# A change to a kernel

A Trainium2 kernel in raw Bass. Each change is traced through the code before it is run; then its result is given, and at the end why.

## The inputs

From the reference program:

~~~python
kernel_name = 'mk_metaformer_d1_conv_nchw1024_r2_adc235'
~~~

The reference program's inputs, by name, type and shape:

~~~text
x: float32 [4, 512, 24, 24]
L0_conv_global_token: float32 [1, 1, 128]
L0_conv_in_proj_w: float32 [512, 128]
L0_conv_conv_w: float32 [256, 4]
L0_conv_conv_b: float32 [256]
L0_conv_x_proj_w: float32 [40, 256]
L0_conv_dt_proj_w: float32 [256, 8]
L0_conv_dt_proj_b: float32 [256]
L0_conv_A_log: float32 [256, 16]
L0_conv_D: float32 [256]
L0_conv_out_proj_w: float32 [128, 256]
L0_ffn_memory_tokens: float32 [256, 128, 512]
L0_ffn_memory_router: float32 [512, 256]
~~~

## The kernel

This version passes the check below. Parts that the changes do not touch are left out, as marked.

~~~python
from contextlib import ExitStack
import concourse.bass as bass
from concourse import mybir
from concourse.bass import ds
F32 = mybir.dt.float32
BF16 = mybir.dt.bfloat16
U32 = mybir.dt.uint32
ACT = mybir.ActivationFunctionType
ALU = mybir.AluOpType
P = 128
BATCH, DIM, HH, WW = 4, 512, 24, 24
Q = DIM // P
HALVES = 2
NS = 16
RANK = 8
TAPS = 4
HIST = TAPS - 1
ROWS = 4
CHUNKS = HH // ROWS
TOK = ROWS * WW
T = TOK * Q
UNITS = CHUNKS * BATCH
SLOT = HIST + T
TOPK = 8
MEM, MT = 256, 128
BC = 2 * NS
PARTS = 3
DTROW = PARTS * BC
XROWS = DTROW + RANK
XP_M = XROWS
NEG_LIMIT = -44.0
EXP_LIMIT = 1.0e19
EPS_C, EPS_T = 1e-6, 1e-5
LOG_C, LOG_D, LOG_G, LOG_H = 0.34222454, 1.83313539, 0.33814541, 1.75319741 ** 2
# ... lines 35 to 45 stand in the diff
    return POOL_STATES.index(n)
def build(nc, x, tok, w_in, conv_w, conv_b, xp_w, dt_w, dt_b, a_log, dvec, op_w, mem, router, out):
    ctx = ExitStack()
    with ctx:
        def sb(name, shape, dt=F32):
            return ctx.enter_context(nc.sbuf_tensor(name, shape, dt))
# ... lines 52 to 65 stand in the diff
        XC = sb("XC", [P, Q, TOK]); SQ = sb("SQ", [P, Q, TOK])
        LNV = sb("LNV", [P, TOK]); RSTD = sb("RSTD", [P, TOK])
        XC2 = sb("XC2", [P, Q, TOK]); SQ2 = sb("SQ2", [P, Q, TOK])
        LNV2 = sb("LNV2", [P, TOK]); RSTD2 = sb("RSTD2", [P, TOK])
        GATES = sb("GATES", [P, 4 * HALVES * T])
        SG, SE, SR, SS = (GATES[:, i * HALVES * T:(i + 1) * HALVES * T].rearrange("p (h t) -> p h t", h=HALVES)
# ... lines 72 to 75 left out
        PT = sb("PT", [DTROW, 2, T], BF16)
        PART = sb("PART", [DTROW, T], BF16)
        LESS = sb("LESS", [DTROW, PARTS - 1, DTROW], BF16)
        XDT0 = sb("XDT0", [P, 1])
        XDT = sb("XDT", [P, T])
        WT = sb("WT", [P, HALVES, TAPS, P])
        WZT = sb("WZT", [P, HALVES, P])
        XPT = sb("XPT", [P, HALVES, XP_M])
        DTW = sb("DTW", [P, HALVES, P])
# ... lines 85 to 92 stand in the diff
        LOGB = sb("LOGB", [P, 2])
        WNAT = SCAN[:, 0:512].rearrange("p (k c) -> p k c", k=4)
# ... lines 95 to 100 left out
        TL = SCAN[:, 2312:2314]; TR = SCAN[:, 2576:2578]; TS = SCAN[:, 2578:2580]; TDT = SCAN[:, 2314:2316]; TDU = SCAN[:, 2316:2318]
        UB = SCAN[:, 2320:2576].rearrange("p (k c) -> p k c", k=2)
# ... lines 103 to 109 stand in the diff
        x0s = small[:, 16:32].rearrange("p (q b) -> p q b", q=Q)
        r0 = small[:, 32:36]
        WBC = small[:, 40:72]
# ... lines 113 to 119 left out
        SCO = XC[0:BATCH, :, :].rearrange("p q t -> p (q t)")[:, 0:MEM]
        IDX = sb("IDX", [BATCH, TOPK], U32)
# ... lines 122 to 128 stand in the diff
        w_loaded = sem("w_loaded"); wc_loaded = sem("wc_loaded"); x_loaded = sem("x_loaded")
        x_first = [sem(f"x_first{b}") for b in range(BATCH)]
        ffn_loaded = sem("ffn_loaded")
        const_ready = sem("const_ready")
        zeroed = sem("zeroed"); ident_ready = sem("ident_ready"); sel_ready = sem("sel_ready")
        less_set = sem("less_set")
        set_pe = sem("set_pe"); set_act = sem("set_act"); set_dve = sem("set_dve")
        mean_ready = sem("mean_ready"); xc_ready = sem("xc_ready"); sq_ready = sem("sq_ready")
        var_ready = sem("var_ready"); ln_done = sem("ln_done"); rstd_ready = sem("rstd_ready")
        xn_part = sem("xn_part"); xn_ready = sem("xn_ready")
        conv_ready = sem("conv_ready"); clamped = sem("clamped"); sg_chain = sem("sg_chain")
        sg_ready = sem("sg_ready"); u_ready = sem("u_ready"); xp_ready = sem("xp_ready")
        hi_ready = sem("hi_ready"); res_ready = sem("res_ready"); res2_ready = sem("res2_ready"); mid_ready = sem("mid_ready")
        parts_ready = sem("parts_ready"); dtp_ready = sem("dtp_ready"); sp_chain = sem("sp_chain")
# ... lines 143 to 149 stand in the diff
        sgz_ready = sem("sgz_ready"); gz_ready = sem("gz_ready"); v_ready = sem("v_ready")
        op_ready = sem("op_ready"); x2_ready = sem("x2_ready")
        mean2_ready = sem("mean2_ready"); xc2_ready = sem("xc2_ready"); sq2_ready = sem("sq2_ready")
        var2_ready = sem("var2_ready"); ln2_done = sem("ln2_done"); rstd2_ready = sem("rstd2_ready")
        xh2_done = sem("xh2_done"); out_ready = sem("out_ready"); stored = sem("stored")
# ... lines 155 to 161 stand in the diff
        WEIGH = {(COMB, 0): 0, (COMB, 2): 1, (COMB, 7): 2, (COMB, 14): 3}
        MIX = {(COMB, 1): 0, (COMB, 4): 1, (COMB, 12): 2, (COMB + 1, 0): 3}
# ... lines 164 to 172 left out
        def by_row_parity(ap_qt, r1):
            return ap_qt[:, 2 * r1:2 * r1 + 2, :].rearrange("p r (h w) -> p h w r", w=WW)
        def seq_rows(ap_t, r1):
            return ap_t.rearrange("p (h r w s) -> p h r w s", h=ROWS, r=2, w=WW)[:, :, r1]
        def over_q(ap):
            return ap.unsqueeze(1).broadcast_to([P, Q, TOK])
        def over_halves(ap):
            return ap.unsqueeze(1).broadcast_to([P, HALVES, T])
        def at(J, unit):
            return isinstance(J, int) and J == unit
        def positive(eng, s, v):
            if isinstance(v, int) and v <= 0:
                return
            assert isinstance(v, int) or v.min_val > 0
            eng.wait_ge(s, v)
        def run_units(eng, step, before_conv=None, before_front=None, first_main=None):
            def unit(J, par, main=True, front=True, back=True, conv=True, norm=True):
# ... lines 190 to 212 left out
        def _(sp):
# ... lines 214 to 216 left out
            sp.dma_start(CW[:, :, :], conv_w.rearrange("(k e) t -> e k t", e=P)).then_inc(wc_loaded, 16)
            sp.dma_start(WNAT, w_in.rearrange("(k e) c -> e k c", e=P)).then_inc(wc_loaded, 16)
            sp.dma_start(Xc[:, 0, 0], xv[0, :, 0]).then_inc(x_first[0], 16)
            sp.dma_start(OPNAT, op_w).then_inc(w_loaded, 16)
# ... lines 221 to 227 stand in the diff
                         dt_w.rearrange("(k e) r -> e k r", e=P)).then_inc(w_loaded, 16)
            sp.dma_start(DTNAT[:, :, XROWS:XROWS + 1],
                         dt_b.rearrange("(k e r) -> e k r", e=P, r=1), allow_slow_non_contiguous=True).then_inc(w_loaded, 16)
            for b in range(1, BATCH):
                sp.dma_start(Xc[:, 0, b], xv[0, :, b]).then_inc(x_first[b], 16)
            for c in range(1, CHUNKS):
                for b in range(BATCH):
                    sp.dma_start(Xc[:, c, b], xv[c, :, b]).then_inc(x_loaded, 16)
            def write_rows(f, p):
                sp.wait_ge(hi_ready, f + 1)
# ... lines 238 to 250 stand in the diff
                             unit_seq(k).rearrange("p (q t) -> p q t", q=Q)).then_inc(stored, 16)
            def spread(J, par, front=True):
                load_c(J, par, 1)
                if front:
                    write_rows(J + 1, 1 - par)
# ... lines 256 to 261 stand in the diff
                for k in range(TOPK):
                    m = sp.value_load(IDX[b:b + 1, k:k + 1], min_val=0, max_val=MEM - 1)
                    sp.dma_start(G[b % 2][:, k], mem[ds(m, 1)].rearrange("a t d -> (a t) d"))\
                        .then_inc(g_loaded[b], 16)
            def store_routed(b):
                sp.wait_ge(comb_done, b + 1)
                for c in range(2):
                    sp.dma_start(ov[c, b], unit_seq(c * BATCH + b).rearrange("p (q t) -> p q t", q=Q))\
                        .then_inc(stored, 16)
# ... lines 271 to 276 stand in the diff
                    spread(c * BATCH + b + 1, 1 - b % 2)
                    store(c, b, c * BATCH + b)
            sp.dma_start(RW, router.rearrange("(p q) m -> p q m", q=Q)).then_inc(ffn_loaded, 16)
# ... lines 280 to 282 left out
            sp.wait_ge(idx_ready, 1)
            sp.wait_ge(stored, 16 * (UNITS - 3))
            gather(0)
            store(CHUNKS - 1, 1, UNITS - 3)
# ... lines 287 to 295 stand in the diff
            store_routed(1)
            store(CHUNKS - 1, 2, UNITS - 2)
# ... lines 298 to 300 left out
            sp.wait_ge(stored, 16 * (UNITS + 2 * BATCH))
        @block.gpsimd
        def _(pool):
            pool.memset(DTNAT, 0.0).then_inc(zeroed, 1)
            pool.memset(MEANW[:, :], 1.0 / DIM).then_inc(const_ready, 1)
            pool.memset(IDENT[:, :], 0.0).then_inc(zeroed, 1)
# ... lines 307 to 311 left out
            pool.affine_select(out=IDENT[:, :], in_=IDENT[:, :], compare_op=ALU.not_equal, fill=1.0,
                               base=0, pattern=[[-1, P]], channel_multiplier=1).then_inc(ident_ready, 1)
            pool.memset(XDT0[:, :], 1.0).then_inc(const_ready, 1)
            pool.memset(XDT[:, :], 1.0).then_inc(const_ready, 1)
            pool.memset(ONE4[:, :], 1.0).then_inc(const_ready, 1)
            for b in range(BATCH):
                pool.memset(XN[:, b * SLOT:b * SLOT + HIST - 1], 0.0).then_inc(const_ready, 1)
            pool.wait_ge(w_loaded, 16 * N_WLOADS)
# ... lines 320 to 330 stand in the diff
                fp = kp = 1 - par
                if back and s == 1:
                    pool.wait_ge(sgz_ready, k + 1)
                    pool.tensor_tensor(GZ[:, :, :], GZ[:, :, :], SGZ[:, :, :], ALU.mult).then_inc(gz_ready, 1)
                if main and (s > 0 or prev) or (s == 0 and prev):
                    n1 = (s - 1) % NS
# ... lines 337 to 362 stand in the diff
                        .then_inc(xh2_done, 1)
                if back and s == 14:
# ... lines 365 to 381 stand in the diff
            act.preload_act_table_set("natural_log_exp_and_others")
            act.wait_ge(const_ready, 7)
            def weights():
                act.wait_ge(w_loaded, 16 * N_WLOADS)
                act.activation(A[:, :, :], AE[:, :, :], ACT.Exp).then_inc(set_act, 1)
                act.activation(NCB[:, :], CB_[:, :], ACT.Copy, scale=-1.0)
                act.wait_ge(set_act, 1)
                act.activation(A[:, :, :], A[:, :, :], ACT.Copy, scale=-1.0).then_inc(set_act, 1)
# ... lines 390 to 395 left out
                for h in range(HALVES):
# ... lines 397 to 399 left out
                    act.activation(XPT[:, h, DTROW:XROWS], xp[:, 0:RANK], ACT.Copy)
                    last = act.activation(DTW[DTROW:XROWS + 1, h], PP[DTROW:XROWS + 1, 1, 128 + h * P:256 + h * P],
                                          ACT.Copy)
# ... lines 403 to 409 stand in the diff
                fp = kp = 1 - par
                if conv and s == 15:
                    act.wait_ge(conv_ready, 2 * (J + 2) + 1)
                    positive(act, u_ready, J + 2)
                    act.activation(SG[:, 0], PP[:, 0, 0:T], ACT.Exp, bias=NCB[:, 0:1], scale=-1.0)
                if front and s == 0:
                    act.wait_ge(conv_ready, 2 * f + 2)
# ... lines 417 to 427 stand in the diff
                    act.activation(SS[:, :, :], SR[:, :, :], ACT.Square, bias=LOGB[:, 1:2]).then_inc(r2_ready, 1)
# ... lines 429 to 437 stand in the diff
                    else:
# ... lines 439 to 445 stand in the diff
                    grp = (s // GRP - 1) % GRP
                    unit = J if s > 1 else J - 1
                    act.wait_ge(scan_done, 2 * (N - 1))
# ... lines 449 to 452 left out
                if at(J, -1) and s == 1:
                    act.wait_ge(set_dve, 3)
                    act.activation(TSG, TUC, ACT.Exp, scale=-1.0).then_inc(set_act, 1)
                if at(J, -1) and s == 2:
# ... lines 457 to 459 left out
                    act.activation(TSG, TSG, ACT.Exp, scale=-1.0).then_inc(set_act, 1)
                if at(J, -1) and s == 4:
                    act.wait_ge(set_pe, 4)
                    act.activation(XDT0[DTROW:XROWS, :], DA[DTROW:XROWS, 0, 8:9], ACT.Copy).then_inc(set_act, 1)
                if at(J, -1) and s == 8:
                    act.wait_ge(set_pe, 5)
                    act.activation(TL, DA[:, 0, 40:42], ACT.Abs).then_inc(set_act, 1)
                if at(J, -1) and s == 9:
                    act.wait_ge(set_act, 9)
                    act.activation(TL, TL, ACT.Exp, scale=-1.0).then_inc(set_act, 1)
                    act.wait_ge(set_act, 10)
                    act.activation(TR, TL, ACT.Ln, bias=LOGB[:, 0:1], scale=1.0 / LOG_C).then_inc(set_act, 1)
                    act.wait_ge(set_act, 11)
                    act.activation(TR, TR, ACT.Exp, scale=-1.0).then_inc(set_act, 1)
                if at(J, -1) and s == 12:
                    act.wait_ge(set_dve, 6)
                    act.activation(TR, TL, ACT.Square, scale=1.0 / LOG_C).then_inc(set_act, 1)
# ... lines 477 to 479 left out
                    act.wait_ge(clamped, f + 1)
                    act.activation(SG[:, :, :], SG[:, :, :], ACT.Ln, bias=1.0).then_inc(sg_chain, 1)
# ... lines 482 to 499 stand in the diff
                    act.wait_ge(z_ready, J + 1)
                    positive(act, gz_ready, J)
                    act.activation(SGZ[:, :, :], PPT, ACT.Exp, scale=-1.0).then_inc(sgz_chain, 1)
                    positive(act, v_ready, J)
                    act.activation(GZ[:, :, :], PPT, ACT.Copy).then_inc(z_clamped, 1)
# ... lines 505 to 507 left out
                if back and s == 12:
# ... lines 509 to 512 left out
                    act.activation(RSTD2[:, :], LNV2[:, :], ACT.Exp, scale=-0.5).then_inc(rstd2_ready, 1)
# ... lines 514 to 516 left out
                if at(J, ROUTE) and s == 12:
                    act.wait_ge(f_pe, 2)
                    act.activation(r0, PP[:, 1, 0:BATCH], ACT.Ln, bias=EPST[:, 0:1]).then_inc(f_act, 1)
                    act.wait_ge(f_act, 2)
                    act.activation(r0, r0, ACT.Exp, scale=-0.5).then_inc(f_act, 1)
                if (J, s) in WEIGH:
# ... lines 523 to 526 left out
                    for kk in range(TOPK):
                        last = act.activation(WI[:, b % 3, kk], IDENT[:, :], ACT.Copy,
                                              scale=WBC[:, b * TOPK + kk:b * TOPK + kk + 1])
                    last.then_inc(w_spread, 1)
                if (J, s) in MIXED:
# ... lines 532 to 535 left out
                    act.activation(MIXT, comb_bank(b).rearrange("p (c q) -> p q c", q=Q), ACT.Copy).then_inc(mix_copied, 1)
                if at(J, ROUTE + 1) and s == 12:
                    act.wait_ge(f_dve, 5)
                    act.activation(WEX, TOP, ACT.Exp, bias=NMX, accum_out=WSUM).then_inc(f_act, 1)
# ... lines 540 to 543 left out
                if norm and s == 12:
# ... lines 545 to 548 left out
                    act.activation(RSTD[:, :], LNV[:, :], ACT.Exp, scale=-0.5).then_inc(rstd_ready, 1)
                if main and s == 14:
                    act.wait_ge(ez_clamped, J + 1)
                    act.activation(SGZ[:, :, :], SGZ[:, :, :], ACT.Ln, bias=1.0).then_inc(sgz_chain, 1)
                if main and s == 15:
# ... lines 554 to 560 stand in the diff
            run_units(act, step, before_conv=weights, first_main=first_main)
        @block.tensor
        def _(pe):
            pe.wait_ge(const_ready, 1)
            def weights():
                pe.wait_ge(ident_ready, 1)
                pe.wait_ge(set_dve, 1)
# ... lines 568 to 571 left out
                pe.wait_ge(w_loaded, 16 * N_WLOADS)
                pe.wait_ge(ln_done, 1)
                for h in range(HALVES):
                    pe.transpose(PP[:, 0, h * P:(h + 1) * P], WNAT[:, HALVES + h], IDENT[:, :])
                    pe.transpose(PP[:, 0, 256 + h * P:256 + (h + 1) * P], OPNAT[:, h * P:(h + 1) * P], IDENT[:, :])
                    pe.transpose(PP[:, 1, h * 40:h * 40 + 40], XPNAT[:, h * P:(h + 1) * P], IDENT[0:40, 0:40])
# ... lines 578 to 605 stand in the diff
                if at(J, -2) and s == 13:
                    for h in range(HALVES):
                        last = pe.matmul(DA[:, 0, h:h + 1], WT[:, h, TAPS - 1], TKC, start=True, stop=True)
                    last.then_inc(set_pe, 1)
                if at(J, -1) and s == 3:
                    pe.wait_ge(set_dve, 5)
# ... lines 612 to 616 left out
                if at(J, -1) and s == 7:
                    pe.wait_ge(set_act, 8)
                    for h in range(HALVES):
                        last = pe.matmul(DA[:, 0, 40 + h:41 + h], DTW[DTROW:XROWS + 1, h],
                                         XDT0[DTROW:XROWS + 1, :], start=True, stop=True, tile_position=(DTROW, 0))
                    last.then_inc(set_pe, 1)
# ... lines 623 to 629 stand in the diff
                    if front:
                        pe.wait_ge(u_ready, f + 1)
# ... lines 632 to 634 left out
                if back and s == 9:
                    pe.wait_ge(x2_ready, k + 1)
                    if front:
                        pe.wait_ge(relu_done, f + 1)
# ... lines 639 to 662 left out
                if (J, s) in MIX:
# ... lines 664 to 667 left out
                    if b == 2:
                        pe.wait_ge(z_clamped, UNITS)
# ... lines 670 to 698 left out
                if norm and s == 9:
                    if isinstance(g, int) and g < BATCH:
                        pe.wait_ge(x_first[g], 16)
                    else:
                        pe.wait_ge(x_loaded, 16 * (UNITS - BATCH))
                    if front:
                        pe.wait_ge(relu_done, f + 1)
# ... lines 706 to 723 left out
                if conv and s >= 13:
                    if s == 13:
                        pe.wait_ge(xn_ready, J + 3)
# ... lines 727 to 730 left out
                        elif front:
                            pe.wait_ge(relu_done, f + 1)
# ... lines 733 to 742 left out
                            last.then_inc(conv_ready, 1)
                if front and s == 4:
# ... lines 745 to 763 stand in the diff
            def first_main():
# ... lines 765 to 771 stand in the diff
            dve.wait_ge(wc_loaded, 32)
            for h in range(HALVES):
                for k in range(TAPS):
                    last = dve.tensor_scalar(WSC[:, h * TAPS + k], WNAT[:, h], CW[:, h, k:k + 1], None, ALU.mult)
            last.then_inc(set_dve, 1)
            def weights():
                dve.wait_ge(w_loaded, 16 * N_WLOADS)
# ... lines 779 to 784 stand in the diff
                    rows = slice(part * BC, (part + 1) * BC)
                    for step in range(part):
                        last = dve.tensor_scalar(LESS[rows, step], IDENT[rows, 0:DTROW], -1.0, None, ALU.mult)
                last.then_inc(less_set, 1)
            X0v = X[:, 0:BATCH * T].rearrange("p (b q t) -> p q b t", b=BATCH, q=Q)[:, :, :, 0]
            def add_routed(b):
# ... lines 791 to 796 left out
                dve.tensor_tensor(o1[:, :, 0:rest], unit_x(BATCH + b)[:, :, 0:rest], ps[:, :, TOK - 1:MT], ALU.add)\
                    .then_inc(comb_done, 1)
# ... lines 799 to 806 stand in the diff
                fp = kp = 1 - par
                if back and s == LAG:
                    dve.wait_ge(ysum_done, NS * (k + 1))
                    dve.wait_ge(gz_ready, k + 1)
                    positive(dve, op_ready, k)
                    dve.tensor_tensor(VV[:, :, :], Yp[:, :, 0:T], GZ[:, :, :], ALU.mult).then_inc(v_ready, 1)
                if main:
# ... lines 814 to 820 stand in the diff
                    positive(dve, out_ready, k)
                    dve.tensor_tensor(XC2[:, :, :], unit_x(k), over_q(STAT2), ALU.subtract).then_inc(xc2_ready, 1)
                if norm and s == 10:
# ... lines 824 to 830 stand in the diff
                if front and s == 3:
                    dve.wait_ge(sg_ready, f + 1)
# ... lines 833 to 836 left out
                if main:
                    if s in POOL_STATES:
                        dve.wait_ge(dbu_pool, NPOOL * J + pool_index(s) + 1)
                    else:
                        dve.wait_ge(dbu_dve, NDVE * J + dve_index(s) + 1)
                    dve.wait_ge(car_saved, 4 * J + s // GRP + 1)
                    for h in range(HALVES):
                        dve.wait_ge(da_ready, 2 * N + h + 1)
                        dve.tensor_tensor_scan(HB[:, s % HRING, h], DA[:, h, 0:T], HB[:, s % HRING, h],
                                               CAR[:, ds(J * NS * HALVES + s * HALVES + h, 1)],
                                               ALU.mult, ALU.add).then_inc(scan_done, 1)
                if at(J, -1) and s == 0:
                    dve.wait_ge(set_pe, 3)
                    dve.tensor_tensor(TUC, DA[:, 0, 0:2], CB_[:, :], ALU.add).then_inc(set_dve, 1)
                    dve.wait_ge(set_dve, 2)
                    dve.tensor_scalar(TUC, TUC, NEG_LIMIT, None, ALU.max).then_inc(set_dve, 1)
                if at(J, -1) and s == 3:
                    dve.wait_ge(set_act, 7)
                    dve.tensor_tensor(TU, TUC, TSG, ALU.mult).then_inc(set_dve, 1)
                    dve.wait_ge(set_dve, 4)
                    dve.tensor_copy(UB, TU.unsqueeze(2).broadcast_to([P, HALVES, P])).then_inc(set_dve, 1)
                if at(J, -1) and s == 10:
                    dve.wait_ge(set_act, 12)
                    dve.tensor_tensor(TL, TL, TR, ALU.mult).then_inc(set_dve, 1)
                if at(J, -1) and s == 13:
                    dve.wait_ge(set_act, 14)
                    dve.scalar_tensor_tensor(out=TL, in0=TR, scalar=LOG_D, in1=TL, op0=ALU.add, op1=ALU.mult)\
                        .then_inc(set_dve, 1)
                    dve.wait_ge(set_dve, 7)
                    dve.scalar_tensor_tensor(out=TL, in0=TS, scalar=LOG_H, in1=TL, op0=ALU.add, op1=ALU.mult)\
                        .then_inc(set_dve, 1)
                    dve.wait_ge(set_dve, 8)
                    dve.scalar_tensor_tensor(out=TDT, in0=DA[:, 0, 40:42], scalar=0.0, in1=TL, op0=ALU.max,
# ... lines 870 to 879 stand in the diff
                                                                                      b=BATCH - 1),
                                    CAR[:, 0:NS * HALVES].unsqueeze(1).broadcast_to([P, BATCH - 1, NS * HALVES]))\
# ... lines 882 to 890 left out
                if at(J, ROUTE + 1) and s == 10:
                    dve.wait_ge(f_pe, 3)
                    dve.tensor_copy(SCO, PP[0:BATCH, 1, 0:MEM]).then_inc(f_dve, 1)
# ... lines 894 to 896 left out
                    dve.tensor_scalar(NMX, TOP[:, 0:1], -1.0, None, ALU.mult).then_inc(f_dve, 1)
                    dve.max_index(IDX[:, :], TOP, SCO).then_inc(idx_ready, 1)
                if at(J, ROUTE + 1) and s == 13:
# ... lines 900 to 902 left out
                    dve.tensor_scalar(WNM, WEX, WRC, None, ALU.mult).then_inc(f_dve, 1)
# ... lines 904 to 907 left out
                if at(J, ROUTE + 1) and s == 15:
                    dve.wait_ge(f_pe, 4)
                    dve.tensor_copy(WBC, PP[:, 1, 0:BATCH * TOPK]).then_inc(f_dve, 1)
                if (J, s) in ADD:
                    add_routed(ADD[(J, s)])
                if back and s == 5:
                    dve.wait_ge(op_ready, k + 1)
                    for r1 in range(2):
# ... lines 916 to 931 stand in the diff
          "L0_conv_x_proj_w", "L0_conv_dt_proj_w", "L0_conv_dt_proj_b", "L0_conv_A_log", "L0_conv_D",
# ... lines 933 to 948 left out
~~~

## The check

Each version is built for the chip and then run in the instruction-level simulator with its race detector on. The run must end, and the outputs must be finite and agree with the reference within bounds. A version can fail by a data race, a semaphore race, a deadlock, NaN or inf, wrong values, a read of memory that it has not written, or a refusal by the build. The simulator fills memory that was never written with NaN and refuses most reads of bytes that still belong to an earlier tile.

## Change 1, to the kernel above

~~~diff
--- before.py
+++ after.py
@@ -35,11 +35,13 @@
 POOL_STATES = (3, 5, 7, 9)
 NPOOL = len(POOL_STATES)
 NDVE = NS - NPOOL
-HRING, MRING, CRING = 8, 4, 8
+HRING, MRING, CRING = 8, 4, 4
 LAG = 3
 GRP = 4
 GROUPS = NS // GRP
 XROW0 = 64
+HP = P // 2
+PAIRS = NS // 2
 def dve_index(n):
     return sum(1 for m in range(n) if m not in POOL_STATES)
 def pool_index(n):
@@ -52,14 +54,16 @@
         def sem(name):
             return ctx.enter_context(nc.semaphore(name))
         X = sb("X", [P, UNITS * T])
-        XN = sb("XN", [P, (UNITS + BATCH) * SLOT])
+        XN = sb("XN", [P, UNITS * SLOT])
         CAR = sb("CAR", [P, (UNITS + BATCH) * NS * HALVES])
         SCAN = sb("SCAN", [P, (HRING + MRING) * HALVES * T])
         HB = SCAN[:, 0:HRING * HALVES * T].rearrange("p (r h t) -> p r h t", r=HRING, h=HALVES)
         M = SCAN[:, HRING * HALVES * T:].rearrange("p (r h t) -> p r h t", r=MRING, h=HALVES)
-        UDT = sb("UDT", [P, 6 * HALVES * T])
-        UDTv = UDT[:, :].rearrange("p (k r h t) -> p k r h t", k=3, r=2, h=HALVES)
-        U, DT, DTU = (UDTv[:, k] for k in range(3))
+        U = sb("U", [P, 2 * HALVES * T])[:, :].rearrange("p (r h t) -> p r h t", r=2, h=HALVES)
+        DTN = sb("DTN", [P, 2 * HALVES * T])
+        DT, DTU = (DTN[:, k * HALVES * T:(k + 1) * HALVES * T].rearrange("p (h t) -> p h t", h=HALVES)
+                   for k in range(2))
+        D4 = sb("D4", [P, 8 * HALVES * T])[:, :].rearrange("p (r k h g t) -> p r k h g t", r=2, k=2, h=HALVES, g=2)
         CS = sb("CS", [P, CRING, T])
         BS = sb("BS", [P, NPOOL, T])
         ROWS_D = nc.dram_tensor("bc_rows", [2, BC, T], F32, kind="Internal").ap()
@@ -85,8 +89,9 @@
         OPT = sb("OPT", [P, HALVES, P])
         DD = sb("DD", [P, HALVES, P])
         IDENT = sb("IDENT", [P, P]); MEANW = sb("MEANW", [P, P])
-        SEL = sb("SEL", [DTROW, NS, P], BF16)
-        A = sb("A", [P, HALVES, NS]); AE = sb("AE", [P, HALVES, NS])
+        SEL = sb("SEL", [DTROW, PAIRS, P], BF16)
+        STK = sb("STK", [P, HP]); TDU4 = sb("TDU4", [P, 2 * HALVES])
+        A = sb("A", [P, 2 * HALVES, PAIRS]); AE = sb("AE", [P, 2 * HALVES, PAIRS])
         CB_ = sb("conv_bias", [P, HALVES]); NCB = sb("minus_conv_bias", [P, HALVES]); DV = sb("DV", [P, HALVES])
         CW = sb("CW", [P, HALVES, TAPS])
         EPSC = sb("EPSC", [P, 1]); EPST = sb("EPST", [P, 1])
@@ -103,7 +108,7 @@
         G = [buf[:, 2 * BATCH * slot:2 * BATCH * slot + TOPK * DIM].rearrange("p (k d) -> p k d", k=TOPK)
              for buf, slot in ((X, T), (XN, SLOT))]
         RW = X[:, 2 * BATCH * T:2 * BATCH * T + Q * MEM].rearrange("p (q m) -> p q m", q=Q)
-        MIXT = DT[:, 0].rearrange("p h t -> p (h t)")[:, 0:DIM].rearrange("p (c q) -> p q c", q=Q)
+        MIXT = DTN[:, 0:DIM].rearrange("p (c q) -> p q c", q=Q)
         WI = GATES[:, :].rearrange("p (b k t) -> p b k t", b=BATCH - 1, t=P)
         small = SQ[:, :, :].rearrange("p q t -> p (q t)")
         x0 = small[:, 0:16].rearrange("p (q b) -> p q b", q=Q)
@@ -122,7 +127,8 @@
         ONE4 = sb("ONE4", [BATCH, P])
         Yp = ctx.enter_context(nc.psum_tensor("Yp", [P, HALVES, 512], F32))
         DA = ctx.enter_context(nc.psum_tensor("DA", [P, HALVES, 512], F32))
-        BB = ctx.enter_context(nc.psum_tensor("BB", [P, 2, 512], F32))
+        BB = ctx.enter_context(nc.psum_tensor("BB", [P, 512], F32))
+        XP = ctx.enter_context(nc.psum_tensor("XP", [P, 512], F32))
         PP = ctx.enter_context(nc.psum_tensor("PP", [P, HALVES, 512], F32))
         STAT = PP[:, 1, 0:TOK]; STAT2 = PP[:, 0, 0:TOK]
         PPT = PP[:, :, 0:T]
@@ -143,7 +149,7 @@
         relu_done = sem("relu_done"); sq_e_ready = sem("sq_e_ready"); cr_ready = sem("cr_ready"); r2_ready = sem("r2_ready"); m1_done = sem("m1_done"); dt_ready = sem("dt_ready"); dtu_ready = sem("dtu_ready")
         b_ready = sem("b_ready"); dbu_dve = sem("dbu_dve"); dbu_pool = sem("dbu_pool")
         rows_written = sem("rows_written")
-        c_loaded = [sem(f"c_loaded{g}") for g in range(2)]; bs_loaded = sem("bs_loaded")
+        c_loaded = [sem(f"c_loaded{g}") for g in range(2)]; bs_loaded = sem("bs_loaded"); d4_loaded = sem("d4_loaded"); tdu4_loaded = sem("tdu4_loaded")
         da_ready = sem("da_ready"); scan_done = sem("scan_done"); car_saved = sem("car_saved")
         m_ready = sem("m_ready"); ysum_done = sem("ysum_done")
         z_ready = sem("z_ready"); z_clamped = sem("z_clamped"); ez_clamped = sem("ez_clamped"); sgz_chain = sem("sgz_chain")
@@ -155,7 +161,7 @@
         f_pe = sem("f_pe"); f_act = sem("f_act"); f_dve = sem("f_dve")
         idx_ready = sem("idx_ready"); g_loaded = [sem(f"g_loaded{b}") for b in range(BATCH)]
         g_used = sem("g_used"); w_spread = sem("w_spread"); mix_copied = sem("mix_copied"); mix_turned = sem("mix_turned"); comb_done = sem("comb_done")
-        N_WLOADS = 8
+        N_WLOADS = 9
         block = ctx.enter_context(nc.Block())
         ROUTE = UNITS - 3
         COMB = UNITS - 1
@@ -221,7 +227,9 @@
             sp.dma_start(XPNAT, xp_w).then_inc(w_loaded, 16)
             sp.dma_start(CB_[:, :], conv_b.rearrange("(k e) -> e k", e=P), allow_slow_non_contiguous=True).then_inc(w_loaded, 16)
             sp.dma_start(DV[:, :], dvec.rearrange("(k e) -> e k", e=P), allow_slow_non_contiguous=True).then_inc(w_loaded, 16)
-            sp.dma_start(AE[:, :, :], a_log.rearrange("(k e) n -> e k n", e=P)).then_inc(w_loaded, 16)
+            for i in range(2):
+                sp.dma_start(AE[i * HP:(i + 1) * HP], a_log[:, i * PAIRS:(i + 1) * PAIRS]
+                             .rearrange("(g d) j -> d g j", d=HP)).then_inc(w_loaded, 16)
             sp.dma_start(TKC, tok.rearrange("a b c -> c (a b)"), allow_slow_non_contiguous=True).then_inc(w_loaded, 16)
             sp.wait_ge(zeroed, 1)
             sp.dma_start(DTNAT[:, :, DTROW:XROWS],
@@ -238,13 +246,25 @@
                 sp.dma_start(ROWS_D[p], XDT[XROW0:DTROW, :]).then_inc(rows_written, 16)
             def load_c(unit, p, gi):
                 positive(sp, m_ready, NS * unit + GRP * (gi - 1))
-                rows = ROWS_D[p, NS + gi * GRP:NS + gi * GRP + GRP]
-                sp.dma_start(CS[:, (gi % 2) * GRP:(gi % 2) * GRP + GRP],
-                             rows.unsqueeze(0).broadcast_to([P, GRP, T])).then_inc(c_loaded[gi % 2], 16)
+                for i in range(2):
+                    rows = ROWS_D[p, NS + i * PAIRS + 2 * gi:NS + i * PAIRS + 2 * gi + 2]
+                    sp.dma_start(CS[i * HP:(i + 1) * HP, (gi % 2) * 2:(gi % 2) * 2 + 2],
+                                 rows.unsqueeze(0).broadcast_to([HP, 2, T])).then_inc(c_loaded[gi % 2], 16)
             def load_b(unit, p):
                 sp.wait_ge(rows_written, 16 * (unit + 1))
-                rows = ROWS_D[p, POOL_STATES[0]:POOL_STATES[-1] + 1:2]
-                sp.dma_start(BS[:, :, :], rows.unsqueeze(0).broadcast_to([P, NPOOL, T])).then_inc(bs_loaded, 16)
+                for i in range(2):
+                    first = i * PAIRS + POOL_STATES[0] // 2
+                    rows = ROWS_D[p, first:first + NPOOL]
+                    sp.dma_start(BS[i * HP:(i + 1) * HP], rows.unsqueeze(0).broadcast_to([HP, NPOOL, T]))\
+                        .then_inc(bs_loaded, 16)
+            def spread_dt(f, p):
+                sp.wait_ge(dtu_ready, f + 1)
+                positive(sp, scan_done, 2 * NS * (f - 1))
+                for g in range(2):
+                    for i in range(2):
+                        sp.dma_start(D4[i * HP:(i + 1) * HP, p, :, :, g].rearrange("p k h t -> p (k h) t"),
+                                     DTN[g * HP:(g + 1) * HP, :].rearrange("p (c t) -> p c t", t=T))\
+                            .then_inc(d4_loaded, 16)
             def store(c, b, k):
                 sp.wait_ge(out_ready, k + 1)
                 sp.dma_start(ov[ds(c, 1), b].rearrange("c p q t -> (c p) q t"),
@@ -256,6 +276,7 @@
                 load_c(J, par, 2)
                 load_c(J, par, 3)
                 if front:
+                    spread_dt(J + 1, 1 - par)
                     load_b(J + 1, 1 - par)
                     load_c(J + 1, 1 - par, 0)
             def gather(b):
@@ -271,6 +292,12 @@
             write_rows(0, 0)
             load_b(0, 0)
             load_c(0, 0, 0)
+            spread_dt(0, 0)
+            sp.wait_ge(set_dve, 10)
+            for g in range(2):
+                for i in range(2):
+                    sp.dma_start(TDU4[i * HP:(i + 1) * HP, g:2 * HALVES:2], TDU[g * HP:(g + 1) * HP],
+                                 allow_slow_non_contiguous=True).then_inc(tdu4_loaded, 16)
             spread(0, 0)
             for c in range(CHUNKS - 1):
                 for b in range(BATCH):
@@ -287,9 +314,9 @@
             load_c(UNITS - 1, 1, 1)
             gather(1)
             load_c(UNITS - 1, 1, 2)
-            load_c(UNITS - 1, 1, 3)
             sp.wait_ge(g_used, 1)
             gather(2)
+            load_c(UNITS - 1, 1, 3)
             sp.wait_ge(g_used, 2)
             gather(3)
             store_routed(0)
@@ -320,11 +347,12 @@
             for b in range(BATCH):
                 pool.tensor_copy(XN[:, b * SLOT + HIST - 1:b * SLOT + HIST], TKC).then_inc(const_ready, 1)
             def selectors():
+                sel = SEL[:, :, :].rearrange("r j (i m) -> r j i m", i=2)
                 pool.memset(SEL[:, :, :], 0.0).then_inc(zeroed, 1)
                 for part in range(PARTS):
                     pool.wait_ge(zeroed, 3 + part)
-                    pool.affine_select(out=SEL[:, :, :], in_=SEL[:, :, :], compare_op=ALU.not_equal, fill=1.0,
-                                       base=-part * BC, pattern=[[-1, NS], [0, P]], channel_multiplier=1)\
+                    pool.affine_select(out=sel, in_=sel, compare_op=ALU.not_equal, fill=1.0, base=-part * BC,
+                                       pattern=[[-1, PAIRS], [-PAIRS, 2], [0, HP]], channel_multiplier=1)\
                         .then_inc(zeroed if part < PARTS - 1 else sel_ready, 1)
             def step(J, par, s, main, front, back, prev, conv, norm):
                 f, k, g, N = J + 1, J - 1, J + 3, NS * J + s
@@ -337,26 +365,30 @@
                     unit1 = J if s else J - 1
                     g1 = n1 // GRP
                     pool.wait_ge(scan_done, 2 * N)
-                    pool.wait_ge(c_loaded[g1 % 2], 16 * (GROUPS // 2 * unit1 + g1 // 2 + 1))
+                    pool.wait_ge(c_loaded[g1 % 2], 32 * (GROUPS // 2 * unit1 + g1 // 2 + 1))
                     positive(pool, ysum_done, N - MRING)
                     pool.tensor_tensor(M[:, n1 % MRING], HB[:, n1 % HRING],
-                                       over_halves(CS[:, n1 % CRING]), ALU.mult).then_inc(m_ready, 1)
+                                       over_halves(CS[:, n1 // 2 % CRING]), ALU.mult).then_inc(m_ready, 1)
                 if front and s == 0:
                     pool.wait_ge(sg_chain, 2 * f + 1)
                     pool.tensor_scalar(SG[:, :, :], SG[:, :, :], EXP_LIMIT, 0.0, ALU.min, ALU.max).then_inc(clamped, 1)
                 if main and s + 2 in POOL_STATES:
                     n2 = s + 2
-                    pool.wait_ge(bs_loaded, 16 * (J + 1))
-                    pool.wait_ge(dtu_ready, J + 1)
+                    pool.wait_ge(bs_loaded, 32 * (J + 1))
+                    pool.wait_ge(d4_loaded, 64 * (J + 1))
                     pool.wait_ge(car_saved, 4 * BATCH + 4 * J + (n2 - HRING) // GRP + 1)
-                    pool.tensor_tensor(HB[:, n2 % HRING], DTU[:, par], over_halves(BS[:, pool_index(n2)]),
+                    pool.tensor_tensor(HB[:, n2 % HRING], D4[:, par, 1, n2 % 2], over_halves(BS[:, pool_index(n2)]),
                                        ALU.mult).then_inc(dbu_pool, 1)
-                if front and s == 11:
+                if front and s == 9:
                     pool.wait_ge(sq_e_ready, f + 1)
                     pool.tensor_tensor(SE[:, :, :], SE[:, :, :], SR[:, :, :], ALU.mult).then_inc(cr_ready, 1)
                 if main and s == 12:
                     pool.wait_ge(sgz_chain, 2 * J + 1)
                     pool.tensor_scalar(SGZ[:, :, :], SGZ[:, :, :], EXP_LIMIT, 0.0, ALU.min, ALU.max).then_inc(ez_clamped, 1)
+                if front and s == 12:
+                    pool.wait_ge(dt_ready, f + 1)
+                    positive(pool, d4_loaded, 64 * f)
+                    pool.tensor_tensor(DTU, DT, U[:, fp], ALU.mult).then_inc(dtu_ready, 1)
                 if back and s == 13:
                     pool.wait_ge(rstd2_ready, k + 1)
                     pool.tensor_tensor(XC2[:, :, :], XC2[:, :, :], over_q(RSTD2[:, :]), ALU.mult)\
@@ -365,17 +397,16 @@
                     pool.wait_ge(xh2_done, k + 1)
                     pool.tensor_tensor(unit_seq(k).rearrange("p (q t) -> p q t", q=Q), XC2[:, :, :], unit_x(k),
                                        ALU.add).then_inc(out_ready, 1)
-                if front and s == 13:
-                    pool.wait_ge(dt_ready, f + 1)
-                    pool.tensor_tensor(DTU[:, fp], DT[:, fp], U[:, fp], ALU.mult).then_inc(dtu_ready, 1)
                 if norm and s == 15:
                     pool.wait_ge(rstd_ready, g + 1)
                     for r1 in range(2):
                         pool.tensor_tensor(seq_rows(unit_seq(g), r1), by_row_parity(XC[:, :, :], r1),
-                                           by_row_parity(over_q(RSTD[:, :]), r1), ALU.mult).then_inc(xn_part, 1)
-                    pool.wait_ge(xn_part, 2 * (g + 1))
-                    pool.tensor_copy(XN[:, ds((g + BATCH) * SLOT, HIST)],
-                                     XN[:, ds(g * SLOT + T, HIST)]).then_inc(xn_ready, 1)
+                                           by_row_parity(over_q(RSTD[:, :]), r1), ALU.mult)\
+                            .then_inc(xn_ready if r1 and g + BATCH >= UNITS else xn_part, 1)
+                    if g + BATCH < UNITS:
+                        pool.wait_ge(xn_part, 2 * (g + 1))
+                        pool.tensor_copy(XN[:, ds((g + BATCH) * SLOT, HIST)],
+                                         XN[:, ds(g * SLOT + T, HIST)]).then_inc(xn_ready, 1)
             run_units(pool, step, before_front=selectors)
         @block.scalar
         def _(act):
@@ -403,7 +434,8 @@
                 last.then_inc(set_act, 1)
             def decay(J, par, n, N, h):
                 positive(act, scan_done, 2 * N - 1 + h)
-                act.activation(DA[:, h, 0:T], DT[:, par, h], ACT.Exp, scale=A[:, h, n:n + 1])\
+                act.activation(DA[:, h, 0:T], D4[:, par, 0, n % 2, h], ACT.Exp,
+                               scale=A[:, n % 2 * 2 + h, n // 2:n // 2 + 1])\
                     .then_inc(da_ready, 1)
             def step(J, par, s, main, front, back, prev, conv, norm):
                 f, k, g, N = J + 1, J - 1, J + 3, NS * J + s
@@ -417,11 +449,11 @@
                     act.activation(SG[:, 1], PP[:, 1, 0:T], ACT.Exp, bias=NCB[:, 1:2], scale=-1.0).then_inc(sg_chain, 1)
                 if front and s == 5:
                     act.wait_ge(res_ready, f + 1)
-                    act.activation(PART[:, :], PP[0:DTROW, 1, 0:T], ACT.Copy).then_inc(mid_ready, 1)
+                    act.activation(PART[:, :], XP[0:DTROW, 0:T], ACT.Copy).then_inc(mid_ready, 1)
                 if front and s == 6:
                     act.wait_ge(res2_ready, f + 1)
-                    act.activation(PT[:, fp], PP[0:DTROW, 1, 0:T], ACT.Copy).then_inc(parts_ready, 1)
-                if front and s == 12:
+                    act.activation(PT[:, fp], XP[0:DTROW, 0:T], ACT.Copy).then_inc(parts_ready, 1)
+                if front and s == 10:
                     act.wait_ge(cr_ready, f + 1)
                     act.activation(SR[:, :, :], SE[:, :, :], ACT.Square, scale=1.0 / LOG_C).then_inc(r2_ready, 1)
                     act.wait_ge(r2_ready, 2 * f + 1)
@@ -429,9 +461,9 @@
                 if front and s == 4:
                     act.wait_ge(xp_ready, f + 1)
                     positive(act, parts_ready, f)
-                    act.activation(PART[:, :], PP[0:DTROW, 1, 0:T], ACT.Copy)
+                    act.activation(PART[:, :], XP[0:DTROW, 0:T], ACT.Copy)
                     positive(act, rows_written, 16 * f)
-                    act.activation(XDT[XROW0:XROWS, :], PP[XROW0:XROWS, 1, 0:T], ACT.Copy).then_inc(hi_ready, 1)
+                    act.activation(XDT[XROW0:XROWS, :], XP[XROW0:XROWS, 0:T], ACT.Copy).then_inc(hi_ready, 1)
                 if main:
                     if s < NS - 1:
                         unit, upar, n1 = J, par, s + 1
@@ -439,7 +471,7 @@
                         unit, upar, n1 = J + 1, 1 - par, 0
                     if s < NS - 1 or front:
                         if n1 == 0:
-                            act.wait_ge(dt_ready, unit + 1)
+                            act.wait_ge(d4_loaded, 64 * (unit + 1))
                         decay(unit, upar, n1, N + 1, 0)
                         decay(unit, upar, n1, N + 1, 1)
                 if s % GRP == 1 and (main and s > 1 or prev and s == 1):
@@ -482,18 +514,18 @@
                 if front and s == 2:
                     act.wait_ge(sg_chain, 2 * f + 2)
                     act.activation(SG[:, :, :], SG[:, :, :], ACT.Exp, scale=-1.0).then_inc(sg_ready, 1)
-                if front and s == 8:
+                if front and s == 6:
                     act.wait_ge(dtp_ready, f + 1)
-                    positive(act, dt_ready, f)
+                    positive(act, d4_loaded, 64 * f)
                     act.activation(SE[:, :, :], PPT, ACT.Abs).then_inc(sp_chain, 1)
-                    act.activation(DT[:, fp], PPT, ACT.Relu).then_inc(relu_done, 1)
-                if front and s == 9:
+                    act.activation(DT, PPT, ACT.Relu).then_inc(relu_done, 1)
+                if front and s == 7:
                     act.wait_ge(sp_chain, 3 * f + 1)
                     act.activation(SE[:, :, :], SE[:, :, :], ACT.Exp, scale=-1.0).then_inc(sp_chain, 1)
                     act.wait_ge(sp_chain, 3 * f + 2)
                     act.activation(SR[:, :, :], SE[:, :, :], ACT.Ln, bias=LOGB[:, 0:1], scale=1.0 / LOG_C)\
                         .then_inc(sp_chain, 1)
-                if front and s == 10:
+                if front and s == 8:
                     act.wait_ge(sp_chain, 3 * f + 3)
                     act.activation(SR[:, :, :], SR[:, :, :], ACT.Exp, scale=-1.0).then_inc(sq_e_ready, 1)
                 if main and s == 11:
@@ -554,7 +586,7 @@
                     act.wait_ge(sgz_chain, 2 * J + 2)
                     act.activation(SGZ[:, :, :], SGZ[:, :, :], ACT.Exp, scale=-1.0).then_inc(sgz_ready, 1)
             def first_main():
-                act.wait_ge(dt_ready, 1)
+                act.wait_ge(d4_loaded, 64)
                 act.wait_ge(car_saved, 4 * BATCH)
                 decay(0, 0, 0, 0, 0)
                 decay(0, 0, 0, 0, 1)
@@ -578,28 +610,26 @@
                     last = pe.transpose(PP[0:XROWS + 1, 1, 128 + h * P:256 + h * P], DTNAT[:, h], IDENT[:, :])
                 last.then_inc(set_pe, 1)
             X0v = X[:, 0:BATCH * T].rearrange("p (b q t) -> p q b t", b=BATCH, q=Q)[:, :, :, 0]
-            def spread_b(unit, par, n):
-                before = NDVE * unit + dve_index(n)
-                positive(pe, dbu_dve, before - 1)
-                pe.matmul(BB[:, dve_index(n) % 2, 0:T], SEL[:, n], PT[:, par], start=True, stop=True)\
-                    .then_inc(b_ready, 1)
+            def spread_b(unit, par, pair):
+                positive(pe, dbu_dve, NDVE * unit + dve_index(2 * pair))
+                pe.matmul(BB[:, 0:T], SEL[:, pair], PT[:, par], start=True, stop=True).then_inc(b_ready, 1)
             def step(J, par, s, main, front, back, prev, conv, norm):
                 f, k, g, N = J + 1, J - 1, J + 3, NS * J + s
                 fp = kp = 1 - par
-                if main:
-                    if s + 2 < NS and s + 2 not in POOL_STATES:
-                        spread_b(J, par, s + 2)
-                    elif s + 2 >= NS and front:
-                        spread_b(J + 1, 1 - par, s + 2 - NS)
                 if main and s >= LAG or prev and s < LAG:
                     n3 = (s - LAG) % NS
                     pe.wait_ge(m_ready, N - LAG + 1)
                     if s == LAG:
                         positive(pe, v_ready, J)
-                    for h in range(HALVES):
-                        last = pe.matmul(Yp[:, h, 0:T], IDENT[:, :], M[:, n3 % MRING, h],
-                                         start=n3 == 0, stop=n3 == NS - 1)
+                    for c in range(2):
+                        last = pe.matmul(Yp[c * HP:(c + 1) * HP, n3 % 2, 0:T], STK[:, :], M[:, n3 % MRING, c],
+                                         start=n3 < 2, stop=n3 >= NS - 2, tile_position=(0, c * HP))
                     last.then_inc(ysum_done, 1)
+                if main and s % 2 == 0:
+                    if s + 2 < NS:
+                        spread_b(J, par, s // 2 + 1)
+                    elif front:
+                        spread_b(J + 1, 1 - par, 0)
                 if main and s == 7:
                     for h in range(HALVES):
                         pe.matmul(Yp[:, h, 0:T], DD[:, h], U[:, par, h], start=False, stop=False)
@@ -623,7 +653,7 @@
                 if front and s == 3:
                     pe.wait_ge(u_ready, f + 1)
                     for h in range(HALVES):
-                        last = pe.matmul(PP[0:XROWS, 1, 0:T], XPT[:, h], U[:, fp, h], start=h == 0, stop=h == 1)
+                        last = pe.matmul(XP[0:XROWS, 0:T], XPT[:, h], U[:, fp, h], start=h == 0, stop=h == 1)
                     last.then_inc(xp_ready, 1)
                 if back and s == 4:
                     pe.wait_ge(v_ready, k + 1)
@@ -745,19 +775,17 @@
                     if at(J, -1):
                         pe.wait_ge(less_set, 2)
                     pe.wait_ge(hi_ready, f + 1)
-                    pe.matmul(PP[0:DTROW, 1, 0:T], LESS[:, 0], PART[:, :], start=False, stop=False,
+                    pe.matmul(XP[0:DTROW, 0:T], LESS[:, 0], PART[:, :], start=False, stop=False,
                               skip_group_check=True).then_inc(res_ready, 1)
                 if front and s == 5:
                     pe.wait_ge(mid_ready, f + 1)
-                    pe.matmul(PP[0:DTROW, 1, 0:T], LESS[:, 1], PART[:, :], start=False, stop=True,
+                    pe.matmul(XP[0:DTROW, 0:T], LESS[:, 1], PART[:, :], start=False, stop=True,
                               skip_group_check=True).then_inc(res2_ready, 1)
-                if front and s == 7:
+                if front and s == 5:
                     pe.wait_ge(hi_ready, f + 1)
                     if back:
                         pe.wait_ge(x2_ready, k + 1)
                     for h in range(HALVES):
-                        if h == 1:
-                            pe.wait_ge(parts_ready, f + 1)
                         last = pe.matmul(PP[:, h, 0:T], DTW[DTROW:XROWS + 1, h], XDT[DTROW:XROWS + 1, :],
                                          start=True, stop=True, tile_position=(DTROW, 0))
                     last.then_inc(dtp_ready, 1)
@@ -765,7 +793,6 @@
                 pe.wait_ge(parts_ready, 1)
                 pe.wait_ge(sel_ready, 1)
                 spread_b(0, 0, 0)
-                spread_b(0, 0, 1)
             run_units(pe, step, before_conv=weights, first_main=first_main)
         @block.vector
         def _(dve):
@@ -779,6 +806,7 @@
                 dve.wait_ge(ident_ready, 1)
                 for h in range(HALVES):
                     dve.tensor_scalar(DD[:, h], IDENT[:, :], DV[:, h:h + 1], None, ALU.mult)
+                dve.tensor_tensor(STK[:, :], IDENT[:, 0:HP], IDENT[:, HP:P], ALU.add)
                 dve.memset(LESS[:, :, :], 0.0).then_inc(less_set, 1)
                 dve.wait_ge(less_set, 1)
                 for part in range(1, PARTS):
@@ -799,8 +827,8 @@
             def drive(unit, par, n, N):
                 positive(dve, m_ready, N - HRING + 1)
                 dve.wait_ge(car_saved, 4 * BATCH + 4 * unit + (n - HRING) // GRP + 1)
-                dve.wait_ge(b_ready, NDVE * unit + dve_index(n) + 1)
-                dve.tensor_tensor(HB[:, n % HRING], DTU[:, par], over_halves(BB[:, dve_index(n) % 2, 0:T]), ALU.mult)\
+                dve.wait_ge(b_ready, PAIRS * unit + n // 2 + 1)
+                dve.tensor_tensor(HB[:, n % HRING], D4[:, par, 1, n % 2], over_halves(BB[:, 0:T]), ALU.mult)\
                     .then_inc(dbu_dve, 1)
             def step(J, par, s, main, front, back, prev, conv, norm):
                 f, k, g, N = J + 1, J - 1, J + 3, NS * J + s
@@ -814,7 +842,7 @@
                     if s + 1 < NS and s + 1 not in POOL_STATES:
                         drive(J, par, s + 1, N + 1)
                     elif s + 1 == NS and front:
-                        dve.wait_ge(dtu_ready, J + 2)
+                        dve.wait_ge(d4_loaded, 64 * (J + 2))
                         drive(J + 1, 1 - par, 0, N + 1)
                 if back and s == 10:
                     dve.wait_ge(mean2_ready, k + 1)
@@ -824,7 +852,7 @@
                     dve.wait_ge(mean_ready, g + 1)
                     positive(dve, xn_ready, g)
                     dve.tensor_tensor(XC[:, :, :], unit_x(g), over_q(STAT), ALU.subtract).then_inc(xc_ready, 1)
-                if front and s == 13:
+                if front and s == 11:
                     dve.wait_ge(r2_ready, 2 * f + 1)
                     dve.scalar_tensor_tensor(out=SE[:, :, :], in0=SR[:, :, :], scalar=LOG_D, in1=SE[:, :, :],
                                              op0=ALU.add, op1=ALU.mult).then_inc(m1_done, 1)
@@ -870,10 +898,14 @@
                                              op1=ALU.add).then_inc(set_dve, 1)
                     dve.wait_ge(set_dve, 9)
                     dve.tensor_tensor(TDU, TDT, TU, ALU.mult).then_inc(set_dve, 1)
-                    dve.wait_ge(set_dve, 10)
-                    for h in range(HALVES):
-                        last = dve.tensor_scalar(CAR[:, 0:NS * HALVES].rearrange("p (n h) -> p n h", h=HALVES)
-                                                 [:, :, h], DA[:, 0, 16:32], TDU[:, h:h + 1], None, ALU.mult)
+                if at(J, -1) and s == 15:
+                    dve.wait_ge(tdu4_loaded, 64)
+                    for i in range(2):
+                        for c in range(2 * HALVES):
+                            last = dve.tensor_scalar(
+                                CAR[i * HP:(i + 1) * HP, c:NS * HALVES:2 * HALVES],
+                                DA[i * HP:(i + 1) * HP, 0, 16 + i * PAIRS:16 + (i + 1) * PAIRS],
+                                TDU4[i * HP:(i + 1) * HP, c:c + 1], None, ALU.mult)
                     last.then_inc(set_dve, 1)
                     dve.wait_ge(set_dve, 11)
                     dve.tensor_copy(CAR[:, NS * HALVES:BATCH * NS * HALVES].rearrange("p (b n) -> p b n",
@@ -916,16 +948,16 @@
                         xr = by_row_parity(unit_x(k), r1)
                         last = dve.tensor_tensor(xr, xr, seq_rows(PP[:, 0, 0:T], r1), ALU.add)
                     last.then_inc(x2_ready, 1)
-                if front and s == 13:
+                if front and s == 11:
                     dve.wait_ge(r2_ready, 2 * f + 2)
                     dve.wait_ge(m1_done, 2 * f + 1)
                     dve.scalar_tensor_tensor(out=SE[:, :, :], in0=SS[:, :, :], scalar=LOG_H, in1=SE[:, :, :],
                                              op0=ALU.add, op1=ALU.mult).then_inc(m1_done, 1)
                     dve.wait_ge(relu_done, f + 1)
                     dve.wait_ge(m1_done, 2 * f + 2)
-                    dve.tensor_tensor(DT[:, fp], DT[:, fp], SE[:, :, :], ALU.add).then_inc(dt_ready, 1)
+                    dve.tensor_tensor(DT, DT, SE[:, :, :], ALU.add).then_inc(dt_ready, 1)
             def first_main():
-                dve.wait_ge(dtu_ready, 1)
+                dve.wait_ge(d4_loaded, 64)
                 drive(0, 0, 0, 0)
             run_units(dve, step, before_conv=weights, first_main=first_main)
 _NAMES = ["x", "L0_conv_global_token", "L0_conv_in_proj_w", "L0_conv_conv_w", "L0_conv_conv_b",
~~~

### Trace

1. Hunks in order.
- Constants: CRING 8→4, new HP=64, PAIRS=8.
- Buffers: XN shrinks to UNITS slots; UDT becomes U, DTN (DT, DTU, single) and D4 (double, by parity); SEL halves; STK and TDU4 are new; A/AE become [P,4,8]; MIXT moves to DTN.
- PSUM: BB falls from two banks to one, and XP takes the other.
- Semaphores: d4_loaded and tdu4_loaded are added; N_WLOADS 8→9.
- SP: AE, load_c and load_b are split in two; spread_dt, the TDU4 loads and a tail reorder are added.
- Pool: selectors, the M and drive operands, softplus steps two earlier, DTU at s=12, XN history only for g+BATCH<UNITS.
- ACT: decay from D4, XP reads, relu at s=6.
- PE: one spread_b per pair, STK matmuls into Yp halves, dtp at s=5.
- DVE: STK, drive from D4, CAR seed at s=15.

2. Does the new layout mean the same numbers? D4 is `p r k h g t`; spread_dt puts `DTN[g*HP:(g+1)*HP]` at partitions i*64, field g. Step n uses h=n%2, pair j=n//2, and partition half i carries state j+8i. AE holds channel g4*64+d; decay picks `n % 2 * 2 + h`, which is channel half times two plus g. For n=5: A column group 2 or 3, j=2, states 2 and 10. SEL is one where r = 32*part + j + 8i, so BB has B rows 2 and 10. BS loads rows i*8+1..i*8+4, the pairs of n=3,5,7,9. CS slot for gi=3 is 2,3, with rows 16+8i+6 and +7; n=14 reads 7%4=3. The layouts agree.

3. Does the output reduction agree? STK = IDENT[:,0:64]+IDENT[:,64:128], so each STK matmul adds partitions d and 64+d, the two state halves. It writes Yp[c*64.., n3%2], channel half n%2, in the layout DD and GZ use. n3=0 and 1 start the two banks, on quadrants 0-1 and 2-3. The Trainium skill's PSUM page says `first_mm` clears only the written quadrants of the bank, so c=1 leaves c=0 intact. DD at s=7 comes after n3=0 to 4; stops are at n3=14,15. Sound.

4. Can the single BB bank be overwritten early? `positive(pe, dbu_dve, NDVE * unit + dve_index(2 * pair))`: pair 1 waits for 2 (n=0,1 consumed); pair 3 waits for 4 (0,1,2,4); pair 0 of the next unit waits for all 12. Readers wait `PAIRS * unit + n // 2 + 1`. Could this deadlock? PE at s=4 waits for n=4, which DVE drives at s=3 from pair 2, issued at PE s=2. At s=14 it waits for n=15, driven at DVE s=14 from pair 7, issued at s=12. No cycle.

5. DTN and D4 lifetimes. Relu at s=6 waits d4_loaded 64*f, and so does the DTU write; both therefore follow the previous copies out of DTN. spread_dt(f) waits scan_done 2*NS*(f-1): for f=2, 32, all scans of unit 0, whose inputs were every reader of parity 0. For f=1 the other parity is fresh. The four DMAs of one f give 64; the next four need dtu_ready f+2, which followed d4_loaded 64*(f+1), so increments of two units never mix. Consumers wait 64*(unit+1): ACT at s=15, DVE at s=15, Pool before each drive, and 64 in first_main. Closed.

6. SP order as a deadlock question. In spread(J), spread_dt(J+1) follows load_c(J,3), which needs m_ready 16J+8. dtu_ready comes from Pool s=12, after DVE s=11, ACT s=10, Pool s=9, ACT s=8. The scans that each asks for are earlier ones: Pool s=12 M needs scan n=11, done in DVE s=11. Nothing there needs load_c(J+1,0), which comes later on SP. DVE s=15 then gets D4. No cycle.

7. dtp moved to PE s=5. It writes PP banks 0 and 1; it waits hi_ready f+1 (after xp, after u_ready, so conv reads are over) and x2_ready k+1 (op result read). DVE's s=5 needs drive n=6, pair 3 from PE s=4, and decay n=5 from ACT s=4. The removed `parts_ready` wait guarded PP bank 1 when XP data lived there; ACT now reads XP. XP's next start at s=3 follows u_ready f+1, which follows ACT s=2, after ACT s=6 of the former unit. LESS matmuls wait hi_ready and mid_ready. Ordered.

8. The initial carry. SP waits set_dve 10 and copies TDU into TDU4 columns g and g+2, so c=2h+g. DVE s=15 waits tdu4_loaded 64, then fills CAR columns c, c+4, ... from DA 16+8i..; scan column 4j+2h+g matches. TDU lies in SCAN 2316:2318, inside HB slot 3: could Pool's n=3 drive overwrite it? It waits for car_saved 15. The visible first car_saved waits (ACT's 4*BATCH) come after this seed, though the increment line itself is left out. At J=-1, SP reaches the copies after dtu_ready 1 from Pool s=12, before DVE s=15 needs them.

9. XN. For g=19 the history goes to slot 23, the last; for g=20 the second product raises xn_ready. Pool cores run their own partitions in order, so its completion covers the first. G in XN ends at 8*387+4096=7192, under 9288. Could g be symbolic in `g + BATCH < UNITS`? run_units is left out; SP's matching loops are plain Python ranges, so no printed line shows it.

10. CS, BS, AE counts: 32 per load_c with waits 32*(...); load_c gi waits for group gi-2 to be used. AE gives two loads and N_WLOADS grows by one. Tail: gather(2) before load_c(23,3) needs g_used 1 from MIX (COMB,1), which needs only gather(0) and weights. MIXT in DTN: ACT passed d4_loaded 64*24 at s=15 of unit 22. All close.

11. Space. XN −6192, UDT to U+DTN+D4 +18432, CS −6144, SEL −2048, STK and TDU4 +272: +4320 bytes per partition. The printed tensors, with lines 72-75 left out, come to about 201,000 bytes of about 212,800, leaving room for roughly three [P,2,T] fp32 buffers (9216). Tight, but no overrun is shown. PSUM remains 2+2+1+1+2=8 banks.

12. Operands: the DMA partition starts are 0 and 64, the STK output at 64 matches tile_position (0,64), and drives read one PSUM input. Pool touches no PSUM. STK precedes less_set on DVE, and PE waits less_set 2.

13. Weighing: no certain fault was found. The riskiest new access is D4's rewrite while decays still read it, closed by `positive(sp, scan_done, 2 * NS * (f - 1))`. Remaining doubt lies in the space margin, the group bookkeeping of DD over two Yp halves, and unseen loop code. The forecast is that the version should pass.

Verdict before the run: it passes the check (chance of passing: 77 in 100).

### Result

The version passed the check. It also gave the right result on a Trainium2 chip.

## Why change 1 passed

A near version failed with a data race:

~~~text
PsumBankConflict: PSUM bank conflict (core 0): PE WRITE(PP) and the earlier DVE READ(PP) both use PSUM bank 7, partitions 0-31, and nothing orders them: the earlier instruction is DVE instruction #72 and engine PE is only synchronized with DVE instructions through #71.
Prior Instruction I-9960 : DVE TensorTensor wait:S[xn_ready]>=3 out=[dt.float32@XC_set:[[384, 128], [1, 384]]] in=[dt.float32@X_set+1152:[[9216, 128], [1, 384]], dt.float32@PP_set+512:[[1024, 128], [0, 4], [1, 96]]] op=AluOpType.subtract  update:S[xc_ready]++1
[cut]
~~~

From that version to this one:

~~~diff
--- before.py
+++ after.py
@@ -622,7 +622,7 @@
                     if s == LAG:
                         positive(pe, v_ready, J)
-                    for g in range(2):
-                        last = pe.matmul(Yp[g * HP:(g + 1) * HP, n3 % 2, 0:T], STK[:, :], M[:, n3 % MRING, g],
-                                         start=n3 < 2, stop=n3 >= NS - 2, tile_position=(0, g * HP))
+                    for c in range(2):
+                        last = pe.matmul(Yp[c * HP:(c + 1) * HP, n3 % 2, 0:T], STK[:, :], M[:, n3 % MRING, c],
+                                         start=n3 < 2, stop=n3 >= NS - 2, tile_position=(0, c * HP))
                     last.then_inc(ysum_done, 1)
                 if main and s % 2 == 0:
@@ -902,9 +902,9 @@
                     dve.wait_ge(tdu4_loaded, 64)
                     for i in range(2):
-                        for g in range(2 * HALVES):
+                        for c in range(2 * HALVES):
                             last = dve.tensor_scalar(
-                                CAR[i * HP:(i + 1) * HP, g:NS * HALVES:2 * HALVES],
+                                CAR[i * HP:(i + 1) * HP, c:NS * HALVES:2 * HALVES],
                                 DA[i * HP:(i + 1) * HP, 0, 16 + i * PAIRS:16 + (i + 1) * PAIRS],
-                                TDU4[i * HP:(i + 1) * HP, g:g + 1], None, ALU.mult)
+                                TDU4[i * HP:(i + 1) * HP, c:c + 1], None, ALU.mult)
                     last.then_inc(set_dve, 1)
                     dve.wait_ge(set_dve, 11)
~~~

The easy place to break was a loop variable. In the tensor engine's `step`, `f, k, g, N = J + 1, J - 1, J + 3, NS * J + s` makes `g` the unit being normalised, and `if norm and s == 9:` still reads it (`isinstance(g, int) and g < BATCH`). The new reduction runs earlier in that call. It holds because it says `for c in range(2):`, so `g` survives.

The near version wrote `for g in range(2):` there. Python leaves `g` at 1 afterwards, so later uses of `g` in that call get 1 instead of `J + 3`.

The message fits. The read is the `XC` subtract with `X_set+1152`, which is 3*384, unit 3, and its wait is `xn_ready` >= 3, so `g` is 3 and `J` is 0. That is the first unit where `main` makes the loop run before s=9; units 0 to 2 were normalised without it. With `g` at 1, a wait of the form `g + 1` asks for 2 rather than 4. Likely the wait for `xc_ready` before the matmul that raises `z_ready` was the weak one; its lines are left out, and the message as printed does not name the writing instruction or its wait. PE then wrote PP bank 7 while unit 3's read was unordered. The rule, one bank and quadrant for two engines only in order, is in the message and the skill's PSUM page. The simulator and a chip run passed this version.

The trace in hindsight. Recounts agree: +4320 bytes, eight PSUM banks, 64 per `spread_dt`, slot 23 for g=19, `car_saved` 15 for n=3.

The reasons closed the layout, `BB`, `D4`, carry and tail risks, but no step tested whether the new loop in the tensor engine's `step` disturbs `g`; step 3 checked its arithmetic only. The risk that broke the near version was therefore never closed.

Step 9 rested on the left-out `run_units`, step 10 on the left-out `MIX` lines, step 11 on left-out tensors. The result settles that the space fits, that `g + BATCH < UNITS` builds, and that the split accumulation groups in `Yp` are accepted.

To carry over. When a change adds a Python loop inside a per-step function, check that its variable does not reuse a name, such as `g` here, from which later waits in the same call are computed.
